# A change to a kernel

A Trainium2 kernel in Tile. Each change is traced through the code before it is run; then its result is given, and at the end why.

## The inputs

The reference program's inputs, by name, type and shape:

~~~text
x: float32 [6250, 64]
src: int32 [206250]
dst: int32 [206250]
edge_attr_64: float32 [206250, 64]
L0_gnn_W3: float32 [128, 64]
L0_gnn_b3: float32 [128]
L0_gnn_W4: float32 [64, 128]
L0_gnn_b4: float32 [64]
L2_gnn_mlp_w1: float32 [64, 64]
L2_gnn_mlp_b1: float32 [64]
L2_gnn_mlp_w2: float32 [64, 64]
L2_gnn_mlp_b2: float32 [64]
L2_gnn_Bw: float32 [64, 64]
L2_gnn_Bb: float32 [64]
L2_gnn_Cw: float32 [64, 64]
L2_gnn_Cb: float32 [64]
L2_gnn_pAw: float32 [64, 64]
L2_gnn_pAb: float32 [64]
L2_gnn_pBw: float32 [64, 64]
L2_gnn_pBb: float32 [64]
~~~

## The kernel

This version passes the check below. Parts that the changes do not touch are left out, as marked.

~~~python
from contextlib import ExitStack
import concourse.bass as bass
import concourse.tile as tile
from concourse import mybir
from concourse.masks import make_identity, make_lower_triangular
from concourse._compat import with_exitstack
F32 = mybir.dt.float32
BF16 = mybir.dt.bfloat16
FP16 = mybir.dt.float16
I32 = mybir.dt.int32
AF = mybir.ActivationFunctionType
OP = mybir.AluOpType
AX = mybir.AxisListType
P = 128
N = 6250
D = 64
NB = 49
NP = NB * P
CB = 7
NC = NB // CB
W = CB * P
E = 206250
J = 8
G = -(-E // (P * J))
# ... lines 25 to 27 left out
NT = 4
# ... lines 29 to 54 left out
):
    nc = tc.nc
    PSUM = bass.MemoryType.PSUM
    const = ctx.enter_context(tc.tile_pool(name="const", bufs=1))
    dram = ctx.enter_context(tc.tile_pool(name="dram", bufs=1, space=bass.MemoryType.DRAM))
# ... lines 60 to 63 left out
    sums = [dram.tile([NP + P, D], F32, name=f"sums{k}") for k in range(NT)]
    Vp_dram = dram.tile([NP, D], F32, name="Vp_dram")
    ident = const.tile([P, P], F32, name="ident")
    make_identity(nc, ident)
    earlier = const.tile([P, P], BF16, name="earlier")
    make_lower_triangular(nc, earlier, val=1.0, diag=False)
    lane = const.tile([P, P], BF16, name="lane")
    nc.gpsimd.iota(lane, pattern=[[1, P]], base=0, channel_multiplier=0,
                   allow_small_or_imprecise_dtypes=True)
    spare_line = const.tile([P, 1], I32, name="spare_line")
    nc.gpsimd.iota(spare_line, pattern=[[1, 1]], base=NA, channel_multiplier=1)
    spare_row = const.tile([P, 1], I32, name="spare_row")
    nc.gpsimd.iota(spare_row, pattern=[[1, 1]], base=NP, channel_multiplier=1)
# ... lines 77 to 80 left out
    X = const.tile([P, NB, D], F32, name="X")
# ... lines 82 to 102 left out
    W3_sb = const.tile([P, D], F32, name="W3_sb")
    nc.scalar.dma_start(W3_sb, W3)
    W4_sb = const.tile([D, P], F32, name="W4_sb")
# ... lines 106 to 112 left out
    BC = const.tile([P, 4 * D], F32, name="BC")
# ... lines 114 to 127 left out
    W3T = const.tile([D, P], F32, name="W3T")
    W4T = const.tile([P, D], F32, name="W4T")
    deg_dst = const.tile([P, NB], F32, name="deg_dst")
# ... lines 131 to 137 left out
    with ExitStack() as ph:
        zpool = ph.enter_context(tc.tile_pool(name="zpool", bufs=1))
        ipool = ph.enter_context(tc.tile_pool(name="ipool", bufs=1))
# ... lines 141 to 160 left out
        T = G * J
        s = src_i.rearrange("p g j -> p (g j)")
        d = dst_i.rearrange("p g j -> p (g j)")
        def ints(name):
            return ipool.tile([P, T], I32, name=name)
# ... lines 166 to 174 left out
        nc.vector.scalar_tensor_tensor(line, s_lo, float(NB), s_hi, op0=OP.mult, op1=OP.add)
        nc.vector.scalar_tensor_tensor(line, chunk, float(NP - 1), line, op0=OP.mult, op1=OP.add)
        nc.vector.scalar_tensor_tensor(line, line, float(CB), d_hi, op0=OP.mult, op1=OP.add)
# ... lines 178 to 182 left out
        digits = {}
        for name, v in (("s_hi", s_hi), ("s_lo", s_lo), ("d_hi", d_hi), ("d_lo", d_lo),
                        ("part", part)):
            digits[name] = ipool.tile([P, T], BF16, name=name + "_b")
# ... lines 187 to 195 left out
            row = bw.tile([P, P * J], I32, name="row")
# ... lines 197 to 201 left out
            before = bw.tile([P, J], I32, name="before")
# ... lines 203 to 227 left out
    node = ctx.enter_context(tc.tile_pool(name="node", bufs=1))
    stat = ctx.enter_context(tc.tile_pool(name="stat", bufs=2))
    def over_features(v, n=NB):
        return v.unsqueeze(2).to_broadcast([P, n, D])
# ... lines 232 to 235 left out
        nc.vector.tensor_scalar(t, deg, float(loops), 1.0, op0=OP.add, op1=OP.max)
# ... lines 237 to 243 left out
    norm0 = inverse_root(deg_dst, 1, "norm0")
    norm1 = inverse_root(deg_src, 0, "norm1")
    norm3 = inverse_root(deg_dst, 0, "norm3")
    def normed(scale=None):
        m = stat.tile([P, NB], F32, name="m")
        nc.vector.tensor_reduce(m, X, axis=AX.X, op=OP.add)
        nc.vector.tensor_scalar_mul(m, m, 1.0 / D)
        H = node.tile([P, NB, D], F32, name="H")
# ... lines 252 to 255 left out
        nc.vector.tensor_reduce(v, q, axis=AX.X, op=OP.add)
        nc.scalar.activation(v, v, AF.Sqrt, bias=eps, scale=1.0 / D)
        nc.vector.reciprocal(v, v)
        nc.vector.scalar_tensor_tensor(H, H, 0.0, over_features(v), op0=OP.max, op1=OP.mult)
# ... lines 260 to 264 left out
    def blocks(c):
        return slice(c * CB, (c + 1) * CB)
# ... lines 267 to 275 left out
        p = psum.tile([P, CB, D], F32, name="p_node")
# ... lines 277 to 287 left out
            p = psum.tile([D, 2, 512], F32, name="p_sum")
# ... lines 289 to 302 left out
            p = psum.tile([D, W], F32, name="p_sum")
# ... lines 304 to 321 left out
    with ExitStack() as ph:
        apool = ph.enter_context(tc.tile_pool(name="apool", bufs=3))
        wpool = ph.enter_context(tc.tile_pool(name="wpool", bufs=2))
        H, U = normed(norm0)
        U2 = node.tile([P, NB, D], F32, name="U", bufs=2)
        with tc.tile_pool(name="ps0", bufs=1, space=PSUM) as psum:
            def hidden(c, y):
                z = wpool.tile([P, CB, D], F32, name="z")
                nc.vector.tensor_add(z, y, U[:, blocks(c), :])
                nc.vector.tensor_mul(z, z, over_features(norm0[:, blocks(c)], CB))
                zT = to_features(wpool, psum, z, 0)
                h = wpool.tile([P, W], F32, name="h")
                p_h = psum.tile([P, W], F32, name="p_h")
                for lo, hi in PIECES:
                    nc.tensor.matmul(p_h[:, lo:hi], W3T, zT[:, lo:hi], start=True, stop=True)
                    nc.scalar.activation(h[:, lo:hi], p_h[:, lo:hi], AF.Relu, bias=b3_c)
                p_v = psum.tile([P, CB, D], F32, name="p_node")
                for k in range(CB):
                    nc.tensor.matmul(p_v[:, k, :], h[:, k * P:(k + 1) * P], W4T,
                                     start=True, stop=True)
                nc.vector.tensor_mul(U2[:, blocks(c), :], p_v,
                                     over_features(norm0[:, blocks(c)], CB))
# ... lines 344 to 351 left out
        H, U = normed(norm1)
        with tc.tile_pool(name="ps1", bufs=1, space=PSUM) as psum:
# ... lines 354 to 358 left out
        H, _ = normed()
        with tc.tile_pool(name="ps2", bufs=2, space=PSUM) as psum:
            for c in range(NC):
                hT = to_features(wpool, psum, H, c)
                aT = wpool.tile([D, W], F32, name="aT")
                for lo, hi in PIECES:
                    p_a = psum.tile([D, 512], F32, name="p_a")
# ... lines 366 to 376 left out
    with ExitStack() as ph:
        mpool = ph.enter_context(tc.tile_pool(name="mpool", bufs=3))
        ps_a = ph.enter_context(tc.tile_pool(name="ps_a", bufs=1, space=PSUM))
        ps_b = ph.enter_context(tc.tile_pool(name="ps_b", bufs=2, space=PSUM))
# ... lines 381 to 387 left out
        def messages(g, v):
# ... lines 389 to 406 left out
            p_bc = ps_b.tile([P, 2, 4, 2, D], F32, name="p_bc", bufs=1)
# ... lines 408 to 414 left out
            gate = mpool.tile([P, J, D], F32, name="gate")
# ... lines 416 to 428 left out
            before = mpool.tile([P, J], I32, name="before")
# ... lines 430 to 433 left out
            p_s = ps_b.tile([P, J, D], F32, name="p_s")
# ... lines 435 to 464 left out
    with ExitStack() as ph:
        apool = ph.enter_context(tc.tile_pool(name="apool", bufs=3))
        wpool = ph.enter_context(tc.tile_pool(name="wpool", bufs=2))
        psum = ph.enter_context(tc.tile_pool(name="ps3", bufs=2, space=PSUM))
        H, U = normed(norm3)
# ... lines 470 to 497 left out
NG = NP // 2
GC = -(-NG // P)
GB = 32
GQ = 2
CW = 448
CS = NP // CW
OF_CHUNK = ((0, 4), (4, CB))
SG = 8
# ... lines 506 to 508 left out
    per = N / E
# ... lines 510 to 517 left out
def fast(ctx, tc, bad, x, src, dst, edge_attr, W3, b3, W4, b4, w1, b1, w2, b2, Bw, Bb, Cw, Cb,
         pAw, pAb, pBw, pBb, out):
    nc = tc.nc
    PSUM = bass.MemoryType.PSUM
    const = ctx.enter_context(tc.tile_pool(name="const", bufs=1))
    dram = ctx.enter_context(tc.tile_pool(name="dram", bufs=1, space=bass.MemoryType.DRAM))
# ... lines 524 to 529 left out
    degs = dram.tile([GC * 2 * P], F32, name="degs")
    Vp_dram = dram.tile([NP, D], F32, name="Vp_dram")
    ident = const.tile([P, P], F32, name="ident")
    make_identity(nc, ident)
    ident_b = const.tile([P, P], BF16, name="ident_b")
    nc.vector.tensor_copy(ident_b, ident)
    twice = const.tile([P, D], F32, name="twice")
# ... lines 537 to 555 left out
    node = ctx.enter_context(tc.tile_pool(name="node", bufs=1, reuse_waits="tile"))
    stat = ctx.enter_context(tc.tile_pool(name="stat", bufs=2, reuse_waits="tile"))
    deg_dst = const.tile([P, NB], F32, name="deg_dst")
    missed = const.tile([P, 3], F32, name="missed")
    def blocks(c):
        return slice(c * CB, (c + 1) * CB)
    def over_features(v, n=CB):
        return v.unsqueeze(2).to_broadcast([P, n, D])
# ... lines 564 to 567 left out
        nc.vector.tensor_scalar(t, deg, float(loops), 1.0, op0=OP.add, op1=OP.max)
# ... lines 569 to 577 left out
        nc.vector.tensor_reduce(m, X_c, axis=AX.X, op=OP.add)
# ... lines 579 to 583 left out
        nc.vector.tensor_reduce(v, q, axis=AX.X, op=OP.add)
        nc.scalar.activation(v, v, AF.Sqrt, bias=eps, scale=1.0 / D)
        nc.vector.reciprocal(v, v)
        nc.vector.scalar_tensor_tensor(h, h, 0.0, over_features(v), op0=OP.max, op1=OP.mult)
    def of_nodes(pool):
        return pool.tile([P, NB, 3, D], BF16, name="U3")
    def split(u, U3, c):
        u3 = U3[:, blocks(c), :, :]
        nc.scalar.activation(u3[:, :, 0, :], u, AF.Copy)
        r = stat.tile([P, CB, D], F32, name="r")
        nc.vector.tensor_sub(r, u, u3[:, :, 0, :])
        nc.scalar.activation(u3[:, :, 1, :], r, AF.Copy)
        nc.vector.tensor_sub(u3[:, :, 2, :], r, u3[:, :, 1, :])
# ... lines 597 to 605 left out
            p = psum.tile([P, 512], F32, name="p_node")
# ... lines 607 to 611 left out
        p = psum.tile([P, 512], F32, name="p_node").rearrange("p (b f) -> p b f", f=D)
# ... lines 613 to 615 left out
    def spread(p, U3, b, at_block, w, first=0, n=NB):
# ... lines 617 to 621 left out
    X = node.tile([P, NB, D], F32, name="X")
    apart = ctx.enter_context(ExitStack())
    early = ExitStack()
    early_pool = early.enter_context(tc.tile_pool(name="early_pool", bufs=1, reuse_waits="tile"))
    def first_stage(ph):
        ipool = ph.enter_context(tc.tile_pool(name="ipool", bufs=1, reuse_waits="tile"))
        rpool = ph.enter_context(tc.tile_pool(name="rpool", bufs=3, reuse_waits="tile"))
        spool = ph.enter_context(tc.tile_pool(name="spool", bufs=3, side="right", reuse_waits="tile"))
        psum = ph.enter_context(tc.tile_pool(name="ps0", bufs=1, space=PSUM, reuse_waits="tile"))
# ... lines 631 to 634 left out
        with tc.tile_pool(name="dpool", bufs=1, reuse_waits="tile") as dpool:
# ... lines 636 to 641 left out
            nc.scalar.dma_start(X, x.rearrange("(b p) f -> p b f", p=P))
# ... lines 643 to 650 left out
            nc.vector.tensor_scalar(beyond, ident[:, P - 1:P], float(2 ** 16), None, op0=OP.mult)
            pads = dst_i[:, K1 - (EP - E):]
            nc.vector.tensor_scalar(pads, pads, beyond, None, op0=OP.add)
# ... lines 654 to 657 left out
            nc.vector.scalar_tensor_tensor(pair[:, :, 0], dst_i, float(NB), hi,
                                           op0=OP.mult, op1=OP.add)
            nc.vector.tensor_copy(pair[:, :, 1], src_i)
            nc.sync.dma_start(pairs[:EP, :].rearrange("(p k) t -> p k t", p=P), pair)
            nc.sync.dma_start(pairs[EP:, :].rearrange("(o e) t -> o (e t)", o=1), none)
        W3_sb = ipool.tile([P, P], F32, name="W3_sb")
        for k in range(2):
            nc.scalar.dma_start(W3_sb[:, k * D:(k + 1) * D], W3)
        W4_sb = ipool.tile([D, P], F32, name="W4_sb")
        nc.scalar.dma_start(W4_sb, W4)
        b3_c = column(b3, 1, "b3_c")
        b4_r = rows(b4, "b4_r")
        W3T = const.tile([P, P], F32, name="W3T")
        W4T = const.tile([P, D], F32, name="W4T")
# ... lines 672 to 677 stand in the diff
        turns = ipool.tile([P, 2 * NB, GQ], BF16, name="turns")
        nc.gpsimd.iota(turns, pattern=[[1, NB], [NB, 2], [0, GQ]], base=0, channel_multiplier=0,
                       allow_small_or_imprecise_dtypes=True)
        begin = ipool.tile([P, GC], F32, name="begin")
        begin_i = ipool.tile([P, GC], I32, name="begin_i")
        exact_i = ipool.tile([P, GC], I32, name="exact_i")
        junk = ipool.tile([P, P], F32, name="junk")
        key = ipool.tile([P, 2, GC * P], BF16, name="key")
        below = ipool.tile([P, 3, GC], F32, name="below")
        opool = ph.enter_context(tc.tile_pool(name="opool", bufs=2, reuse_waits="tile"))
        wpool = ph.enter_context(tc.tile_pool(name="wpool", bufs=1, reuse_waits="tile"))
        H0 = of_nodes(early_pool).rearrange("p b t f -> p (b t f)").bitcast(F32)[
            :, :NB * D].rearrange("p (b f) -> p b f", f=D)
        parts = {}
        def centred(c):
            h, X_c = H0[:, blocks(c), :], X[:, blocks(c), :]
            m = stat.tile([P, CB], F32, name="m")
            nc.vector.tensor_reduce(m, X_c, axis=AX.X, op=OP.add)
            nc.vector.tensor_scalar_mul(m, m, 1.0 / D)
            nc.vector.tensor_sub(h, X_c, over_features(m))
            parts["q", c] = stat.tile([P, CB, D], F32, name="q")
            nc.scalar.activation(parts["q", c], h, AF.Square)
        def deviation(c):
            v = parts["v", c] = stat.tile([P, CB], F32, name="v")
            nc.vector.tensor_reduce(v, parts.pop(("q", c)), axis=AX.X, op=OP.add)
            nc.scalar.activation(v, v, AF.Sqrt, bias=eps, scale=1.0 / D)
        def scaled(c):
            h, v = H0[:, blocks(c), :], parts.pop(("v", c))
            nc.vector.reciprocal(v, v)
            nc.vector.scalar_tensor_tensor(h, h, 0.0, over_features(v), op0=OP.max, op1=OP.mult)
        def scanned(c):
            w = min(max(int(c * 2 * P * E / N / LOOK) - 22, 0), NS - SW)
            nc.vector.tensor_scalar(junk, near[:, w:w + SW], start_of[:, c:c + 1],
                                    float(w - 1), op0=OP.is_lt, op1=OP.add,
# ... lines 712 to 716 left out
        def portions(s):
            lo, hi = OF_CHUNK[s % 2]
            return (hi - lo) * P // 2 // (2 * SG)
        strips = {}
        def one_hots(s, q, n):
            at = (s // 2 * W + OF_CHUNK[s % 2][0] * P) // 2 + q * 2 * SG
            lo = opool.tile([P, GB // GQ, 128, GQ], BF16, name="lo")
            hd = opool.tile([P, GB // GQ, 2 * NB, GQ], BF16, name="hd")
            for t, of, k in ((hd, turns, 0), (lo, count, 1)):
                t = t[:, :n * SG]
                nc.vector.tensor_tensor(
                    t, of.unsqueeze(1).to_broadcast(t.shape),
                    key[:, k, at:at + n * 2 * SG].rearrange("p (h j) -> p h j", j=GQ)
                    .unsqueeze(2).to_broadcast(t.shape),
                    op=OP.is_equal)
            return s, q, n, lo, hd
        def placed(s, q, n, lo, hd):
            if q == 0:
                strips[s] = new_strip()
            for r in range(2 * n):
                p = psum.tile([P, SG, P], F32, name="p_a", bufs=2)
                for j in range(SG):
                    g = r * SG + j
                    nc.tensor.matmul(p[:, j, :2 * NB], lo[:, g // GQ, :, g % GQ],
                                     hd[:, g // GQ, :, g % GQ], start=True, stop=True)
                col = 2 * (q * 2 + r) * SG
                nc.scalar.activation(
                    strips[s][:, :, col:col + 2 * SG].rearrange("p b (j l) -> p b j l", l=2),
                    p[:, :, :2 * NB].rearrange("p j (b l) -> p b j l", l=2), AF.Copy,
                    saturate=False)
                if r % 2:
                    if q + n == portions(s) and r == 2 * n - 1:
                        lo_, hi_ = OF_CHUNK[s % 2]
# ... lines 750 to 758 stand in the diff
        for c in range(NC + 2):
            norms += [(1.4, centred, c)] * (c < NC)
            norms += [(0.6, deviation, c - 1)] * (0 <= c - 1 < NC)
            norms += [(0.8, scaled, c - 2)] * (c >= 2)
        for _, f, *args in norms[:3]:
            f(*args)
        fill += norms[3:]
        for c in range(3):
            scanned(c)
        begun_at(0, 3)
        near_of, run_of, digits_of, credit, singles = {}, {}, {}, 0.0, 0
        for i in range(GC + 7):
            if i < GC:
                near_of[i] = rpool.tile([P, LOOK, 2], F32, name="near2")
                nc.gpsimd.indirect_dma_start(
                    out=near_of[i].rearrange("p e t -> p (e t)"), out_offset=None, in_=pairs[:, :],
                    in_offset=bass.IndirectOffsetOnAxis(ap=begin_i[:, i:i + 1], axis=0))
            if 0 <= i - 2 < GC:
                c = i - 2
                n = rpool.tile([P, 1], F32, name="n")
                nc.vector.tensor_scalar(junk[:, :LOOK], near_of.pop(c)[:, :, 0],
                                        start_of[:, c:c + 1], 0.0,
                                        op0=OP.is_lt, op1=OP.add, accum_out=n)
                nc.vector.tensor_add(exact_i[:, c:c + 1], begin[:, c:c + 1], n)
            if 0 <= i - 3 < GC:
                c = i - 3
                run_of[c] = rpool.tile([P, P, 2], F32, name="run")
# ... lines 786 to 806 stand in the diff
                    for k in range(3):
                        less = rpool.tile([P, 9 * P], BF16, name="less", bufs=2)
                        nc.vector.tensor_scalar(
                            less[:, :(c + 1 - c0) * P], key[:, 0, c0 * P:(c + 1) * P],
                            float(k * NB), None, op0=OP.is_lt)
                        for i_ in range(c0, c + 1):
                            nc.tensor.matmul(p[:, k * 9 + i_ - c0:k * 9 + i_ - c0 + 1],
                                             less[:, (i_ - c0) * P:(i_ - c0 + 1) * P],
                                             count[:, 1, 0:1], start=True, stop=True)
                    nc.vector.tensor_copy(
                        below[:, :, c0:c + 1],
                        p[:, :27].rearrange("p (k i) -> p k i", k=3)[:, :, :c + 1 - c0])
            credit += 1.4
            while credit > 0:
                cost, f, *args = fill.pop(0) if fill else (2.0, whole, 0, singles)
                singles += f is whole
# ... lines 823 to 853 stand in the diff
        units = [(c, d0, min(2, hi - d0), (c * CB + d0 + min(2, hi - d0)) * P // 2 // (2 * SG),
                  2 * c + k)
                 for c in range(NC) for k, (lo, hi) in enumerate(OF_CHUNK)
                 for d0 in range(lo, hi, 2)]
        finished = []
        def convolve():
            for c, d0, m, upto, s in units:
                yield upto
                lo = OF_CHUNK[s % 2][0]
                if c not in zs:
                    zs[c] = wpool.tile([P, CB, D], F32, name="z", bufs=2) if c < NC - 1 else \
                        early_pool.tile([P, CB, D], F32, name="z")
                at = c * CB + d0
                p = psum.tile([P, 512], F32, name="p_sum", bufs=2)
                nc.tensor.matmul(p[:, :m * 3 * D], ident_b,
                                 U3[:, at:at + m, :, :].rearrange("p b t f -> p (b t f)"),
                                 start=True, stop=False)
                for b in range(NB):
                    for d in range(m):
                        nc.tensor.matmul(
                            p[:, d * 3 * D:(d + 1) * 3 * D],
                            strips[s][:, b, (d0 - lo + d) * P:(d0 - lo + d + 1) * P],
                            U3[:, b, :, :].rearrange("p t f -> p (t f)"),
# ... lines 877 to 888 stand in the diff
        def sums(n, built):
            while n > 0 and state["upto"] <= built:
                state["upto"] = next(steps, 10 ** 9)
                state["done"] += 1
                n -= 1
        def hidden(c, wpool, psum):
            z = zs[c]
            nc.vector.tensor_mul(z, z, over_features(norm0[:, blocks(c)]))
            yield
            p_t = psum.tile([P, 512], F32, name="p_node")
            for k in range(4):
                b = min(2 * k, CB - 2)
                nc.tensor.transpose(p_t[:, k * P:(k + 1) * P],
                                    z[:, b:b + 2, :].rearrange("p b f -> p (b f)"), ident)
            zT = wpool.tile([P, 512], F32, name="feat")
            nc.scalar.activation(zT, p_t, AF.Copy)
            yield
            h = wpool.tile([P, 2, 512], F32, name="h")
            for k in range(2):
                p_h = psum.tile([P, 512], F32, name="p_node")
                nc.tensor.matmul(p_h, W3T[k * D:(k + 1) * D, :], zT[k * D:(k + 1) * D, :],
                                 start=True, stop=True)
                nc.scalar.activation(h[:, k, :], p_h, AF.Relu, bias=b3_c)
                yield
            p_v = psum.tile([P, 512], F32, name="p_node").rearrange("p (b f) -> p b f", f=D)
            for b in range(CB):
                k, q = (b % 2, b // 2) if b < CB - 1 else (1, 3)
                nc.tensor.matmul(p_v[:, b, :], h[:, k, q * P:(q + 1) * P], W4T,
# ... lines 917 to 951 stand in the diff
        assert state["upto"] == 10 ** 9 and built == NP // 2 // (2 * SG)
        return norm0, norm3, V3, b4_r, hidden
    with ExitStack() as ph, tc.manual_schedule(
            engines={ET.PE, ET.DVE, ET.Activation, ET.Pool}):
        norm0, norm3, V3, b4_r, hidden = first_stage(ph)
    def normed_and_split(h, U3, c, scale):
        normed(h, X[:, blocks(c), :])
        u = stat.tile([P, CB, D], F32, name="u")
        nc.vector.tensor_mul(u, h, over_features(scale[:, blocks(c)]))
        split(u, U3, c)
    def gather(apool, wpool, psum, U3, then, beside=iter(())):
        zeros = wpool.tile([P, 6 * D], BF16, name="zeros", bufs=1)
        nc.vector.memset(zeros, 0.0)
        for c in range(NC):
            p = [psum.tile([P, 512], F32, name=f"p_acc{q}") for q in range(4)]
            for k in range(NC):
                t = apool.tile([P, CB, W], COUNT, name="piece")
                nc.sync.dma_start(t, A[c][:, blocks(k), :])
                for d in range(CB):
                    if k == 0 and d % 2 == 0:
                        nc.tensor.matmul(p[d // 2][:, :6 * D], ident_b, zeros,
                                         start=True, stop=False)
                    for b in range(CB):
                        nc.tensor.matmul(
                            p[d // 2][:, d % 2 * 3 * D:(d % 2 + 1) * 3 * D],
                            t[:, b, d * P:(d + 1) * P],
                            U3[:, k * CB + b, :, :].rearrange("p t f -> p (t f)"),
                            start=False, stop=(k == NC - 1 and b == CB - 1 and d in (1, 3, 5, 6)))
                for _ in range(2 - (c > 0 or k > 4)):
                    next(beside, None)
            z = wpool.tile([P, CB, D], F32, name="zg")
            for q in range(4):
                n = min(2, CB - 2 * q)
                nc.vector.tensor_reduce(
                    z[:, 2 * q:2 * q + n, :],
                    p[q][:, :n * 3 * D].rearrange("p (d t f) -> p d f t", t=3, f=D),
                    axis=AX.X, op=OP.add)
            then(c, z)
    def prepared(psum):
        cpool = apart.enter_context(tc.tile_pool(name="cpool", bufs=1, side="right", reuse_waits="tile"))
        before = ExitStack()
        tpool = before.enter_context(tc.tile_pool(name="tpool", bufs=1, side="right", reuse_waits="tile"))
# ... lines 994 to 997 left out
        BC = cpool.tile([P, 4 * D], F32, name="BC")
# ... lines 999 to 1002 left out
        bias = tpool.tile([1, 4, 2, D], F32, name="bias")
# ... lines 1004 to 1010 left out
        GH = G // 2
# ... lines 1012 to 1015 left out
        def row(i):
            rows_i.append(tpool.tile([GH, P, J], I32, name="rows_i", bufs=2))
# ... lines 1018 to 1020 left out
        for _ in range(6):
            yield
        for i in range(4):
# ... lines 1024 to 1027 left out
            yield
            for j0 in range(0, J, 4):
                p = psum.tile([P, 4, GH], F32, name="p_turn", bufs=2)
                for j in range(4):
                    nc.tensor.transpose(p[:, j, :], rows_f[:, j0 + j, :], ident[:GH, :GH])
                nc.vector.tensor_copy(halves_of[i][1][:, :, j0:j0 + 4],
                                      p.rearrange("p j g -> p g j"))
                yield
        nc.vector.tensor_copy(bias3[0], bias)
        nc.vector.tensor_sub(rest, bias, bias3[0])
# ... lines 1038 to 1040 left out
        BC_b = cpool.tile([3, 8 * D], BF16, name="BC_b")
        for k in range(3):
            nc.gpsimd.dma_start(BC_b[k:k + 1, :], bias3[k].rearrange("o a b f -> o (a b f)"))
        ones = cpool.tile([3, P], BF16, name="ones")
        nc.vector.memset(ones, 1.0)
        yield
        origin = tpool.tile([P, G], F32, name="origin")
        g0 = 0
        for g in range(1, G + 1):
            if g == G or window(g) != window(g0):
                nc.gpsimd.memset(origin[:, g0:g], float(window(g0) * QN))
                g0 = g
        rel = tpool.tile([P, G, J], F32, name="rel")
        nc.vector.tensor_tensor(rel, dst_g, origin.unsqueeze(2).to_broadcast([P, G, J]),
                                op=OP.subtract)
        yield
        off = tpool.tile([P, G, J], F32, name="off")
        nc.vector.tensor_scalar(off, rel, float(P), None, op0=OP.is_ge)
        nc.vector.tensor_scalar(rel, rel, 0.0, None, op0=OP.is_lt)
        nc.vector.tensor_add(off, off, rel)
        nc.vector.tensor_reduce(missed[:, 1:2], off.rearrange("p g j -> p (g j)"), axis=AX.X,
# ... lines 1062 to 1076 stand in the diff
                     BC, BC_b, ones, src_g, lane, own, count))
    made = []
    with ExitStack() as ph:
        wpool = ph.enter_context(tc.tile_pool(name="wpool", bufs=2, reuse_waits="tile"))
        values = []
        with tc.tile_pool(name="apool", bufs=7, reuse_waits="tile") as apool, \
                tc.tile_pool(name="ps1", bufs=1, space=PSUM, reuse_waits="tile") as psum:
            def convolved(c, z):
                add_whole(z, V3, c)
                nc.vector.tensor_mul(z, z, over_features(norm0[:, blocks(c)]))
                nc.vector.tensor_add(z, z, over_blocks(b4_r, CB))
                nc.vector.tensor_add(X[:, blocks(c), :], X[:, blocks(c), :], z)
                h = wpool.tile([P, CB, D], F32, name="h")
                if c == 0:
                    values.append(of_nodes(node))
                normed_and_split(h, values[0], c, norm3)
            with tc.manual_schedule(engines={ET.PE, ET.DVE}):
                gather(apool, wpool, psum, V3, convolved, (
                    step for steps in (hidden(NC - 1, wpool, psum), prepared(psum))
                    for step in steps))
        U3 = values[0]
# ... lines 1098 to 1101 left out
        with tc.tile_pool(name="apool", bufs=8, reuse_waits="tile") as apool, \
                tc.tile_pool(name="ps2", bufs=1, space=PSUM, reuse_waits="tile") as psum:
            def turned(c, z):
                nc.vector.tensor_mul(z, z, over_features(norm3[:, blocks(c)]))
                nc.vector.tensor_add(X[:, blocks(c), :], X[:, blocks(c), :], z)
                h = wpool.tile([P, CB, D], F32, name="h")
                normed(h, X[:, blocks(c), :])
                p_h = psum.tile([P, 512], F32, name="p_node")
                for k in range(4):
                    b = min(2 * k, CB - 2)
                    nc.tensor.transpose(p_h[:, k * P:(k + 1) * P],
                                        h[:, b:b + 2, :].rearrange("p b f -> p (b f)"), ident)
                hT = wpool.tile([P, 512], F32, name="hT")
                nc.scalar.activation(hT, p_h, AF.Copy)
                p_a = psum.tile([P, 512], F32, name="p_a")
# ... lines 1117 to 1133 left out
    H = late.tile([P, NB, D], F32, name="H")
    U3 = of_nodes(node)
# ... lines 1136 to 1138 left out
    with ExitStack() as ph:
        cpool, w1_d, w2_d, b1_c, b2_c, BC, BC_b, ones, src_g, lane, own, count = made.pop()
        mpool = ph.enter_context(tc.tile_pool(name="mpool", bufs=3, reuse_waits="tile"))
        ps_a = ph.enter_context(tc.tile_pool(name="ps_a", bufs=1, space=PSUM, reuse_waits="tile"))
# ... lines 1143 to 1172 left out
            p = ps_a.tile([P, 4, P], F32, name="p_sum", bufs=2)
# ... lines 1174 to 1184 left out
        def partial(i, s):
            t = held["here", i, s // 2]
            p = ps_a.tile([P, 512], F32, name="p_sum", bufs=2)
# ... lines 1188 to 1190 left out
            def added():
                if i == 0:
                    nc.vector.tensor_copy(Y[:, s, :], p[:, :CW])
                else:
                    nc.vector.tensor_add(Y[:, s, :], Y[:, s, :], p[:, :CW])
# ... lines 1196 to 1221 left out
        def finished(c):
# ... lines 1223 to 1228 left out
            normed_and_split(H[:, blocks(c), :], U3, c, norm3)
            if c < NC - 1:
# ... lines 1231 to 1234 left out
        last = {b: g for g in range(G) for b, _, _ in halves(g)}
        ends = [last[c * CB + CB - 1] for c in range(NC)]
        BC_AT, M_AT, SUM_AT, ADD_AT = 3, 4, 5, 6
        of = [{} for _ in range(G)]
        ends = [e + ADD_AT for e in ends]
        def loaded(g):
            of[g]["e"] = mpool.tile([P, J * D], F32, name="e", bufs=6)
            nc.sync.dma_start(of[g]["e"], edge_attr[g * P * J:(g + 1) * P * J, :].rearrange(
                "(p j) f -> p (j f)", j=J))
        def fetched(g):
            v = of[g]["v"] = mpool.tile([P, J, D], F32, name="v", bufs=4)
            for j in range(J):
                nc.gpsimd.indirect_dma_start(
                    out=v[:, j, :], out_offset=None, in_=Vp_dram[:, :],
                    in_offset=bass.IndirectOffsetOnAxis(ap=src_g[:, g, j:j + 1], axis=0))
        def turned_edges(g):
            p = of[g]["p_e"] = ps_a.tile([P, 512], F32, name="p_e")
            e = of[g].pop("e")
            for k in range(J // 2):
                nc.tensor.transpose(p[:, k * P:(k + 1) * P], e[:, k * P:(k + 1) * P], ident)
        def layer(g, w, x, p):
            of[g][p] = ps_a.tile([P, 512], F32, name=p)
            nc.tensor.matmul(of[g][p], w, of[g].pop(x), start=True, stop=True)
        def evicted(g, p, t, **how):
            of[g][t] = mpool.tile([P, 512], F32, name=t)
            nc.scalar.activation(of[g][t], of[g].pop(p), **how)
        def gates_and_shifts(g):
            p_bc = of[g]["p_bc"] = ps_a.tile([P, J, 2, D], F32, name="p_bc")
            h2 = of[g].pop("h2")
            for b in range(2):
                nc.tensor.matmul(p_bc[:, 4 * b:4 * b + 4].rearrange("p j o f -> p (j o f)"), ones,
                                 BC_b, start=True, stop=False)
                for k in range(2):
                    q = 2 * b + k
# ... lines 1269 to 1300 stand in the diff
                if b in begun:
                    nc.vector.scalar_tensor_tensor(H[:, b, :], r, part, H[:, b, :],
                                                   op0=OP.mult, op1=OP.add)
                else:
                    nc.vector.tensor_scalar(H[:, b, :], r, part, None, op0=OP.mult)
                    begun.add(b)
            return [b // CB for b, _, _ in halves(g) if last[b] == g and b % CB == CB - 1]
        def slot(i):
            def at(later):
                return 0 <= i - later < G
            if i + 4 < G:
                loaded(i + 4)
            if at(3):
                evicted(i - 3, "p_2", "h2", func=AF.Relu, bias=b2_c)
            if at(M_AT):
                gated(i - M_AT)
                clipped(i - M_AT)
            if at(0):
                fetched(i)
                turned_edges(i)
# ... lines 1321 to 1335 stand in the diff
            if at(BC_AT):
                gates_and_shifts(i - BC_AT)
            if at(0):
                evicted(i, "p_e", "eT", func=AF.Copy)
# ... lines 1340 to 1346 stand in the diff
                summed(i - SUM_AT)
            for c in done:
                finished(c)
        for g in range(4):
            loaded(g)
        with tc.manual_schedule(engines={ET.PE, ET.Activation, ET.DVE}):
            for i in range(G + ADD_AT):
                slot(i)
            read_them()
        assert not todo and len(crossings) == 28 * 2 * CB
        nc.vector.tensor_reduce(missed[:, 2:3], unlike, axis=AX.X, op=OP.add)
        ones_c = cpool.tile([P, P], F32, name="ones_c")
        nc.vector.memset(ones_c, 1.0)
        p_m = ps_a.tile([P, 512], F32, name="p_e")
        nc.tensor.matmul(p_m[:, :3], ones_c, missed, start=True, stop=True)
        of_all = cpool.tile([P, 3], F32, name="of_all")
        nc.vector.tensor_scalar(of_all[:, 0:1], p_m[:, 0:1], float(E), None, op0=OP.not_equal)
        nc.vector.tensor_copy(of_all[:, 1:3], p_m[:, 1:3])
# ... lines 1365 to 1368 left out
    with ExitStack() as ph:
        apool = ph.enter_context(tc.tile_pool(name="apool", bufs=6, reuse_waits="tile"))
        wpool = ph.enter_context(tc.tile_pool(name="wpool", bufs=2, reuse_waits="tile"))
        psum = ph.enter_context(tc.tile_pool(name="ps4", bufs=1, space=PSUM, reuse_waits="tile"))
        upool = ph.enter_context(tc.tile_pool(name="upool", bufs=1, reuse_waits="tile"))
        for layer in range(3):
            V3 = of_nodes((upool, node)[layer]) if layer < 2 else None
            def propagated(c, y):
                z = wpool.tile([P, CB, D], F32, name="z")
                s3 = over_features(norm3[:, blocks(c)])
                nc.vector.tensor_mul(z, y, s3)
                if V3 is not None:
                    u = wpool.tile([P, CB, D], F32, name="u")
                    nc.vector.tensor_mul(u, z, s3)
                    split(u, V3, c)
                h = H[:, blocks(c), :]
                nc.vector.tensor_add(h, h, z)
                if V3 is None:
# ... lines 1387 to 1403 left out
                    p = psum.tile([P, 512], F32, name="p_sum", bufs=2)
# ... lines 1405 to 1410 left out
            U3 = V3
def gnn_kernel(tc, *args):
    nc = tc.nc
    with tc.tile_pool(name="verdict", bufs=1) as verdict:
# ... lines 1415 to 1424 left out
def kernel(**inputs):
# ... lines 1426 to 1430 left out
    for name in _INS:
# ... lines 1432 to 1436 left out
        args.append(nc.dram_tensor(f"in_{name}", a.shape, mybir.dt.from_np(a.dtype),
                                   kind="ExternalInput").ap())
    args.append(nc.dram_tensor("out_0", (N, D), F32, kind="ExternalOutput").ap())
# ... lines 1440 to 1443 left out
~~~

## The check

Each version is built for the chip and then run in the instruction-level simulator with its race detector on. The run must end, and the outputs must be finite and agree with the reference within bounds. A version can fail by a data race, a semaphore race, a deadlock, NaN or inf, wrong values, a read of memory that it has not written, or a refusal by the build. The simulator fills memory that was never written with NaN and refuses most reads of bytes that still belong to an earlier tile. Tile gives a tile its slot at its first write; tiles of one tag take their slots in the order in which the code first writes them, while other ready work may be reordered; a deadlock over slots is found when the kernel is built.

## Change 1, to the kernel above

~~~diff
--- before.py
+++ after.py
@@ -672,6 +672,15 @@
         start_of = ipool.tile([P, GC], F32, name="start_of")
         nc.gpsimd.iota(start_of, pattern=[[2 * NB * P, GC]], base=0, channel_multiplier=2 * NB,
                        allow_small_or_imprecise_dtypes=True)
+        minus = ipool.tile([P, GC], F32, name="minus")
+        nc.gpsimd.iota(minus, pattern=[[-2 * NB * P, GC]], base=0, channel_multiplier=-2 * NB,
+                       allow_small_or_imprecise_dtypes=True)
+        deg = ipool.tile([P, 2, 2, GC], F32, name="deg")
+        nc.gpsimd.memset(deg, 0.0)
+        spread_2 = ipool.tile([P, 2, P], F32, name="spread_2")
+        nc.gpsimd.memset(spread_2, 0.0)
+        for k in range(2):
+            nc.gpsimd.tensor_copy(spread_2[:, k, k::2], twice)
         count = ipool.tile([P, 128, GQ], BF16, name="count")
         nc.gpsimd.iota(count, pattern=[[1, 128], [0, GQ]], base=0, channel_multiplier=0,
                        allow_small_or_imprecise_dtypes=True)
@@ -750,9 +759,13 @@
                         nc.sync.dma_start(strip_of(s, slice(0, NB)),
                                           strips[s][:, :, :(hi_ - lo_) * P])
                     yield
+        waiting = []
+        def place():
+            while waiting:
+                for _ in placed(*waiting.pop(0)):
+                    pass
         def whole(s, q):
-            for _ in placed(*one_hots(s, q, 1)):
-                pass
+            waiting.append(one_hots(s, q, 1))
         fill = [(0.4, scanned, c) for c in range(3, 10)] + [(0.3, begun_at, 3, 10)]
         fill += [(0.4, scanned, c) for c in range(10, GC)] + [(0.3, begun_at, 10, GC)]
         norms = []
@@ -786,21 +799,24 @@
                 nc.gpsimd.indirect_dma_start(
                     out=run_of[c].rearrange("p e t -> p (e t)"), out_offset=None, in_=pairs[:, :],
                     in_offset=bass.IndirectOffsetOnAxis(ap=exact_i[:, c:c + 1], axis=0))
+            if 0 <= i - 6 < GC:
+                c = i - 6
+                nc.scalar.activation(key[:, :, c * P:(c + 1) * P],
+                                     digits_of.pop(c)[:, :2 * P].rearrange("p (k s) -> p k s", k=2),
+                                     AF.Copy)
             if 0 <= i - 5 < GC:
                 c = i - 5
                 run = run_of.pop(c)
-                digits = digits_of[c] = rpool.tile([P, 2, P], BF16, name="digits")
-                nc.vector.tensor_scalar(digits[:, 0, :], run[:, :, 0], start_of[:, c:c + 1], None,
-                                        op0=OP.subtract)
+                digits = rpool.tile([P, 2, P], BF16, name="digits")
+                nc.scalar.activation(digits[:, 0, :], run[:, :, 0], AF.Identity,
+                                     bias=minus[:, c:c + 1])
                 nc.scalar.activation(digits[:, 1, :], run[:, :, 1], AF.Copy)
+                p = digits_of[c] = psum.tile([P, 1024], BF16, name="p_dig")
+                for k in range(2):
+                    nc.tensor.transpose(p[:, k * P:(k + 1) * P], digits[:, k, :], ident_b)
+            place()
             if 0 <= i - 6 < GC:
                 c = i - 6
-                p = psum.tile([P, 1024], BF16, name="p_dig")
-                digits = digits_of.pop(c)
-                for k in range(2):
-                    nc.tensor.transpose(p[:, k * P:(k + 1) * P], digits[:, k, :], ident_b)
-                nc.vector.tensor_copy(key[:, :, c * P:(c + 1) * P],
-                                      p[:, :2 * P].rearrange("p (k s) -> p k s", k=2))
                 if c % 9 == 8 or c == GC - 1:
                     c0 = c // 9 * 9
                     p = psum.tile([P, 512], F32, name="p_node")
@@ -823,31 +839,20 @@
                 f(*args)
                 credit -= cost
         assert singles <= portions(0) and not fill
-        deg = ipool.tile([P, 2, GC], F32, name="deg")
-        nc.vector.tensor_sub(deg, below[:, 1:, :], below[:, :2, :])
-        nc.vector.tensor_reduce(missed[:, 0:1], deg.rearrange("p l c -> p (l c)"), axis=AX.X,
-                                op=OP.add)
-        by_col = ipool.tile([GC, P, 2], F32, name="by_col")
+        for h in range(2):
+            at = slice(h * D, (h + 1) * D)
+            nc.vector.tensor_sub(deg[at, :, h, :], below[at, 1:, :], below[at, :2, :])
         p = psum.tile([P, 512], F32, name="p_node")
         for k in range(2):
-            nc.tensor.transpose(p[:GC, k * P:(k + 1) * P], deg[:, k, :], ident)
-        nc.vector.tensor_copy(by_col, p[:GC, :2 * P].rearrange("c (l p) -> c p l", l=2))
-        nc.sync.dma_start(degs.rearrange("(c e) -> c e", c=GC),
-                          by_col.rearrange("c p l -> c (p l)"))
-        by_block = ipool.tile([NB, P], F32, name="by_block")
-        nc.sync.dma_start(by_block, degs[:NP].rearrange("(b p) -> b p", p=P))
+            nc.tensor.matmul(p[:, :2 * GC], spread_2[:, k, :],
+                             deg[:, k].rearrange("p h c -> p (h c)"), start=(k == 0), stop=(k == 1))
         jobs = [(s, q) for s in range(CS) for q in range(portions(s))][singles:]
-        for _ in range(2 + len(jobs) % 2):
+        place()
+        if len(jobs) % 2:
             whole(*jobs.pop(0))
-        p = psum.tile([P, SG, P], F32, name="p_a", bufs=2)
-        nc.tensor.transpose(p[:, 0, :], W3_sb, ident)
-        nc.vector.tensor_copy(W3T, p[:, 0, :])
-        p = psum.tile([P, SG, P], F32, name="p_a", bufs=2)
-        nc.tensor.transpose(p[:, 0, :D], W4_sb, ident[:D, :D])
-        nc.vector.tensor_copy(W4T, p[:, 0, :D])
-        p = psum.tile([P, 512], F32, name="p_node")
-        nc.tensor.transpose(p[:, :NB], by_block, ident[:NB, :NB])
-        nc.vector.tensor_copy(deg_dst, p[:, :NB])
+        for h in range(2):
+            n = (NB + 1 - h) // 2
+            nc.vector.tensor_copy(deg_dst[:, h::2], p[:, h * GC:h * GC + n])
         norm0 = inverse_root(deg_dst, 1, "norm0")
         U3 = of_nodes(node)
         zs = {}
@@ -877,12 +882,17 @@
                             start=False, stop=(b == NB - 1 and d == m - 1))
                         if (b, d) != (NB - 1, m - 1):
                             yield upto
+                owed.append((c, d0, m, p))
+        owed = []
+        def added():
+            for c, d0, m, p in owed:
                 nc.vector.tensor_reduce(
                     zs[c][:, d0:d0 + m, :],
                     p[:, :m * 3 * D].rearrange("p (d t f) -> p d f t", t=3, f=D),
                     axis=AX.X, op=OP.add)
                 if d0 + m == CB:
                     finished.append(c)
+            owed.clear()
         steps = convolve()
         state = {"upto": next(steps), "done": 0}
         total = NB * NB
@@ -917,35 +927,66 @@
                                  start=True, stop=True)
                 if b == CB // 2:
                     yield
+            yield
             nc.vector.tensor_mul(z, p_v[:, :CB, :], over_features(norm0[:, blocks(c)]))
+            nc.scalar.activation(V3[:, blocks(c), 0, :], z, AF.Copy)
             yield
-            split(z, V3, c)
-        built = portions(0) * CS // 2 + portions(1) * CS // 2 - len(jobs)
+            r = stat.tile([P, CB, D], F32, name="r")
+            nc.vector.tensor_sub(r, z, V3[:, blocks(c), 0, :])
+            nc.scalar.activation(V3[:, blocks(c), 1, :], r, AF.Copy)
+            yield
+            nc.vector.tensor_sub(V3[:, blocks(c), 2, :], r, V3[:, blocks(c), 1, :])
+        built = portions(0) * CS // 2 + portions(1) * CS // 2 - len(jobs) - len(waiting)
+        us = {}
+        for c in range(NC + 2):
+            if c < NC:
+                us[c] = wpool.tile([P, CB, D], F32, name="z", bufs=2)
+                nc.vector.tensor_mul(us[c], H0[:, blocks(c), :], over_features(norm0[:, blocks(c)]))
+                nc.scalar.activation(U3[:, blocks(c), 0, :], us[c], AF.Copy)
+            if 0 <= c - 1 < NC:
+                r = us["r", c - 1] = stat.tile([P, CB, D], F32, name="r")
+                nc.vector.tensor_sub(r, us.pop(c - 1), U3[:, blocks(c - 1), 0, :])
+                nc.scalar.activation(U3[:, blocks(c - 1), 1, :], r, AF.Copy)
+            if c >= 2:
+                nc.vector.tensor_sub(U3[:, blocks(c - 2), 2, :], us.pop(("r", c - 2)),
+                                     U3[:, blocks(c - 2), 1, :])
+                if c == 2 and waiting:
+                    place()
+                    built += 1
+                sums(2 * CB, built)
         ready = one_hots(*jobs[0], 2)
-        for c in range(NC):
-            u = wpool.tile([P, CB, D], F32, name="z", bufs=2)
-            nc.vector.tensor_mul(u, H0[:, blocks(c), :], over_features(norm0[:, blocks(c)]))
-            split(u, U3, c)
-            sums(2 * CB, built)
+        nc.vector.tensor_reduce(missed[:, 0:1], deg.rearrange("p l h c -> p (l h c)"), axis=AX.X,
+                                op=OP.add)
+        p = psum.tile([P, SG, P], F32, name="p_a", bufs=2)
+        nc.tensor.transpose(p[:, 0, :], W3_sb, ident)
+        nc.vector.tensor_copy(W3T, p[:, 0, :])
+        p = psum.tile([P, SG, P], F32, name="p_a", bufs=2)
+        nc.tensor.transpose(p[:, 0, :D], W4_sb, ident[:D, :D])
+        nc.vector.tensor_copy(W4T, p[:, 0, :D])
         V3 = of_nodes(early_pool)
         norm3 = inverse_root(deg_dst, 0, "norm3")
         layers, at = [], 0
+        def layer_step():
+            while finished and finished[0] < NC - 1:
+                layers.append(hidden(finished.pop(0), wpool, psum))
+            if layers and next(layers[0], "end") == "end":
+                layers.pop(0)
         for k in range(0, len(jobs), 2):
             coming = one_hots(*jobs[k + 2], 2) if k + 2 < len(jobs) else None
             for _ in placed(*ready):
-                built += 1
+                added()
                 at += 1
                 left = max(len(jobs) + 5 - at, 1)
                 sums(-(-(total - state["done"]) // left), built)
-                while finished and finished[0] < NC - 1:
-                    layers.append(hidden(finished.pop(0), wpool, psum))
-                if at % 3 == 0 and layers and next(layers[0], "end") == "end":
-                    layers.pop(0)
+                built += 1
+                if at % 2 == 0:
+                    layer_step()
             ready = coming
         while state["done"] < total:
+            added()
             sums(14, built)
-            if layers and next(layers[0], "end") == "end":
-                layers.pop(0)
+            layer_step()
+        added()
         for steps_ in layers:
             for _ in steps_:
                 pass
@@ -1062,15 +1103,15 @@
                                 op=OP.add)
         yield
         nc.vector.tensor_scalar(dst_g, dst_g, P - 1, None, op0=OP.bitwise_and)
-        lane = cpool.tile([P, G, J], BF16, name="lane")
+        lane = cpool.tile([P, G, J], F32, name="lane")
         nc.vector.tensor_copy(lane, dst_g)
         own = cpool.tile([P, P // QN, 2], F32, name="own")
         nc.vector.memset(own[:, :, 0], 0.0)
         for q in range(P // QN):
             nc.vector.memset(own[q * QN:(q + 1) * QN, :q + 1, 0], 1.0)
         nc.vector.tensor_scalar(own[:, :, 1], own[:, :, 0], -1.0, 1.0, op0=OP.mult, op1=OP.add)
-        count = cpool.tile([P, P, J], BF16, name="count")
-        nc.gpsimd.iota(count, pattern=[[1, P], [0, J]], base=0, channel_multiplier=0,
+        count = cpool.tile([P, P], BF16, name="count")
+        nc.gpsimd.iota(count, pattern=[[1, P]], base=0, channel_multiplier=0,
                        allow_small_or_imprecise_dtypes=True)
         before.close()
         made.append((cpool, w1_d, w2_d, b1_c, b2_c,
@@ -1269,32 +1310,38 @@
                     nc.tensor.matmul(p_bc[:, 2 * q:2 * q + 2].rearrange("p j o f -> p (j o f)"),
                                      h2[:, q * P:(q + 1) * P], BC, start=False, stop=(k == 1))
         def gated(g):
-            gate = of[g]["gate"] = mpool.tile([P, J, D], F32, name="gate")
-            nc.scalar.activation(gate, of[g]["p_bc"][:, :, 0, :], AF.Sigmoid)
+            gate = of[g]["p_bc"][:, :, 0, :]
+            nc.scalar.activation(gate, gate, AF.Sigmoid)
         def clipped(g):
             m = of[g]["m"] = mpool.tile([P, J, D], F32, name="m")
-            nc.vector.tensor_mul(m, of[g].pop("gate"), of[g].pop("v"))
-            nc.vector.tensor_add(m, m, of[g].pop("p_bc")[:, :, 1, :])
+            p_bc = of[g].pop("p_bc")
+            nc.vector.tensor_mul(m, p_bc[:, :, 0, :], of[g].pop("v"))
+            nc.vector.tensor_add(m, m, p_bc[:, :, 1, :])
             nc.vector.tensor_scalar_max(m, m, EPS)
         def squared(g):
-            m = of[g]["m"]
+            m = of[g].pop("m")
             m3 = of[g]["m3"] = mpool.tile([P, J, 3, D], BF16, name="m3")
+            p_m = of[g]["p_m"] = ps_a.tile([P, 512], F32, name="p_sum", bufs=2).rearrange(
+                "p (j f) -> p j f", f=D)
             nc.scalar.activation(m3[:, :, 0, :], m, AF.Square)
-            nc.scalar.activation(m, m, AF.Square)
+            nc.scalar.activation(p_m, m, AF.Square)
         def compared_nodes(g):
-            to = of[g]["to"] = mpool.tile([P, P, J], BF16, name="to")
-            nc.vector.tensor_tensor(
-                to, count, lane[:, g, :].unsqueeze(1).to_broadcast([P, P, J]), op=OP.is_equal)
+            to = of[g]["to"] = mpool.tile([P, J, P], BF16, name="to")
+            for j in range(J):
+                nc.vector.tensor_scalar(to[:, j, :], count, lane[:, g, j:j + 1], None,
+                                        op0=OP.is_equal)
         def summed(g):
-            p = of[g]["p_s"] = ps_a.tile([P, 512], F32, name="p_s")[:, :3 * D]
+            of[g]["p_s"] = ps_a.tile([P, 512], F32, name="p_s")
+            p = of[g]["p_s"][:, :3 * D]
             m3, to = of[g].pop("m3"), of[g].pop("to")
             for j in range(J):
-                nc.tensor.matmul(p, to[:, :, j], m3[:, j].rearrange("p t f -> p (t f)"),
+                nc.tensor.matmul(p, to[:, j, :], m3[:, j].rearrange("p t f -> p (t f)"),
                                  start=(j == 0), stop=(j == J - 1))
         begun = set()
         def added_to_nodes(g):
-            r = mpool.tile([P, D], F32, name="r_s")
-            nc.vector.tensor_reduce(r, of[g].pop("p_s").rearrange("p (t f) -> p f t", f=D),
+            p = of[g].pop("p_s")
+            r = p[:, 3 * D:4 * D]
+            nc.vector.tensor_reduce(r, p[:, :3 * D].rearrange("p (t f) -> p f t", f=D),
                                     axis=AX.X, op=OP.add)
             for k, (b, q0, q1) in enumerate(halves(g)):
                 part = own[:, q1 if k else q0, k:k + 1]
@@ -1321,15 +1368,14 @@
             read_them()
             if at(1):
                 layer(i - 1, w1_d, "eT", "p_1")
-            if at(M_AT):
-                squared(i - M_AT)
             n = -(-len(todo) // max(min(k for k in ends if k >= i) + 1 - i, 1))
             some_of(n - n // 2)
             if at(M_AT):
+                squared(i - M_AT)
                 compared_nodes(i - M_AT)
-                m, m3 = of[i - M_AT].pop("m"), of[i - M_AT]["m3"]
-                nc.vector.tensor_sub(m, m, m3[:, :, 0, :])
-                nc.scalar.activation(m3[:, :, 1, :], m, AF.Copy)
+                p_m, m3 = of[i - M_AT].pop("p_m"), of[i - M_AT]["m3"]
+                nc.vector.tensor_sub(p_m, p_m, m3[:, :, 0, :])
+                nc.scalar.activation(m3[:, :, 1, :], p_m, AF.Copy)
             done = added_to_nodes(i - ADD_AT) if at(ADD_AT) else []
             if at(2):
                 layer(i - 2, w2_d, "h1", "p_2")
@@ -1340,7 +1386,7 @@
             if at(1):
                 evicted(i - 1, "p_1", "h1", func=AF.Relu, bias=b1_c)
             if at(M_AT):
-                nc.vector.tensor_sub(m3[:, :, 2, :], m, m3[:, :, 1, :])
+                nc.vector.tensor_sub(m3[:, :, 2, :], p_m, m3[:, :, 1, :])
             read_them()
             some_of(n // 2)
             if at(SUM_AT):
~~~

### Trace

1. Hunks in order.
- Adds `minus` (negative iota), `deg` [P,2,2,GC], and `spread_2` built from `twice`.
- `whole` queues one-hots in `waiting`; `place` emits them.
- The digit subtraction moves to ScalarE; `p_dig` is written at i-5 and copied to `key` at i-6.
- `deg_dst` comes from two matmuls into `p_node`; the DRAM trip through `degs` goes.
- The `p_sum` reduce is deferred through `owed` and `added`.
- `hidden` gains yields, the `U3` split is pipelined, the W3T/W4T transposes move, `built += 1` follows `sums`.
- `lane` becomes F32, `count` becomes [P,P].
- The gate is computed in place in `p_bc`; `p_m` takes tag `p_sum`; `to` is [P,J,P]; `r` lives in `p_s`.
- The last two hunks move `squared` after `some_of` and read `p_m`.

2. `minus`. GC = ceil(3136/128) = 25. The extreme value is -(12544·24 + 98·127) = -313502, exact in fp32. Identity with bias `minus[:, c:c + 1]` gives `run - start_of`, the old value, again written as BF16.

3. Can the single `p_dig` slot block? At i=5 the transposes write it for c=0. At i=6 the `key` copy of c=0 stands before `psum.tile(... "p_dig")` for c=1. At i=30 the copy of c=24 runs and nothing new is allocated. The reader always precedes the next writer, and `less` reads `key` after the copy in the same trip.

4. Does `waiting` outgrow `opool` (bufs=2)? Fill costs 22·0.4 + 0.6 + (19.6 − 3.4) = 25.6. Credit is 32·1.4 = 44.8. Nine singles leave 1.2, so singles = 10, within portions(0) = 16. A single costs 2.0 against 1.4 per trip, so at most one is queued before the next `place()`. Jobs: 7·(16+12) − 10 = 186, even, so `waiting` is empty after the final `place()` and `built` = 10. `ready` and `coming` then hold the two slots.

5. Degrees. The old path stored `degs[c·256 + 2p + l]`, so the block is 2c + (p ≥ 64) and the lane is 2(p mod 64) + l. The new code writes `deg[at, :, h, :]` for half h over a memset of zeros. `spread_2[p, k, 2j+k] = twice[p, j]`. The lines that fill `twice` are left out; with two stacked identities the matmul sends p to lane 2(p mod 64)+k, column h·25+c. `start=(k == 0)` opens one group over 50 columns. `deg_dst[:, 0::2]` has 25 columns and n = 25; `[:, 1::2]` has 24 and n = 24. Both SBUF inputs of each `tensor_sub` start on the same partition. The `missed` sum only gains zeros.

6. Pipelined split. `us[c]` (tag `z`, 2 slots) is written at c and last read at c+1, before `us[c+2]` is written. `r` (stat, 2 slots) is written at c+1 and last read at c+2, after the next `r` is written: two live, which fits. Does `sums(14, built)` read unwritten `U3`? The first unit has upto = 2·128/2/16 = 8 ≤ 10. At c=2 all three parts of chunk 0 are written, and the 14 steps read blocks 0..6. At c=5 they read blocks 21..27, chunk 3, finished on the line above. At c=8 they read 42..48; step 98 appends to `owed` and yields upto = 16. `owed` is bound before `next(steps)`. `zs[0]` is first written in `added()`, after every `us` tile is read.

7. Can a third `p_sum` tile be written before the first is reduced? `added()` runs ahead of every `sums` call, and the shortest unit has 49 steps. The step count starts at ceil(2303/190) = 13; at `at` = 183 about 147 steps remain over 8, giving 19. Staying under 49, one call finishes at most one unit and opens the next in the other slot. The final `added()` drains the last unit. `built` ends at 10 + 186 = 196 and `done` at 7·343 = 2401, as the assert requires. Passing `built` before the increment only delays reads of `strips`.

8. `zs` slots. `hidden(c)` now needs 9 steps, and `z` is last read at step 8. A chunk spans about 28 values of `at`, which is 14 `layer_step` calls. `zs[c+2]` is first written more than 343 steps after chunk c finishes, so `z` is already free. Only `layers[0]` advances, so `p_node` and `r` have one holder. W3T and W4T are written before any `hidden` starts.

9. Is `V3` chunk 6 complete before `gather` reads it at c=0, k=6? `next(beside)` runs twice for k=0..4 and once for k=5: 11 calls. The last `tensor_sub` into `V3[..., 2, :]` is emitted at call 9, two calls ahead of need.

10. Edge-stage operands. The sigmoid writes fp32 in place into `p_bc`. The Trainium skill, PSUM — Partial Sum Buffer, states that ScalarE and VectorE may write 4-byte types to PSUM and that a VectorE instruction may take at most one tensor input from PSUM. `tensor_mul(m, p_bc[...0...], v)`, `tensor_add(m, m, p_bc[...1...])`, `tensor_sub(p_m, p_m, m3...)`, `tensor_sub(m3[:, :, 2, :], p_m, ...)` and `scalar_tensor_tensor(H, r, part, H)` each have one. `clipped(i-4)` precedes `gates_and_shifts(i-3)`, whose `start=True` matmul rewrites each bank. `r` occupies columns 192..255 of `p_s`, apart from the matmul's 0..191, and is written by the reduce before it is read. ScalarE and VectorE accesses to one tile are ordered by Tile's dependencies. `to[p, j, n]` is 1 where n equals `lane[p, g, j]`, matching `to[:, j, :]` as the stationary operand.

11. `p_m` shares two `p_sum` slots with `partial` and the crossings. It is written after `some_of(n - n // 2)` and released before the second `read_them()`. A deadlock needs two unread `p_sum` tiles out of that first `some_of`. `some_of`, `read_them` and the size of `todo` are left out. No new tag is added, so `ps_a` keeps p_e, p_1, p_2, p_s, two banks of p_bc and two of p_sum: 8 banks.

12. SBUF. `lane` grows by 3232 bytes and `count` shrinks by 1792, net 1440. `gate` frees 6144. The first stage changes by under 1 KiB. The total cannot be formed from the printed lines.

13. Weighing. No printed line yields a certain fault: slot orders, read-before-write counts and operand rules all close. The open items are the `p_sum` sharing in step 11, which would show as a deadlock at build, and the SBUF margin. The riskiest new access that can be traced is the early `U3` read in `sums(2 * CB, built)`, closed by the `tensor_sub` into `U3[:, blocks(c - 2), 2, :]` just above it. The version is expected to pass.

Verdict before the run: it passes the check (chance of passing: 74 in 100).

### Result

The version passed the check. It also gave the right result on a Trainium2 chip.

## Why change 1 passed

A near version failed with a data race:

~~~text
PsumBankConflict: PSUM bank conflict (core 0): PE WRITE(p_node_1055) and the earlier PE WRITE(p_node_1055) both use PSUM bank 1, partitions 0-31, and nothing orders them: the earlier instruction is PE instruction #540 and engine PE is only synchronized with PE instructions through #538. PSUM collision: two Tensor Engine matmuls from different row tiles (stationary operands at SBUF partitions 0 and 64, tiling mode 64x128) write the same PSUM bank quadrant (partitions 0-127 and 0-127) without ordering. The PE array runs different row tiles of one tiling mode concurrently; on trn2 this is NRT error 1004 (PSUM_COLLISION) at 4 or more fp32 columns per matmul and silently wrong sums at 1-2 columns [cut]
~~~

From that version to this one:

~~~diff
--- before.py
+++ after.py
@@ -676,4 +676,6 @@
         nc.gpsimd.iota(minus, pattern=[[-2 * NB * P, GC]], base=0, channel_multiplier=-2 * NB,
                        allow_small_or_imprecise_dtypes=True)
+        deg = ipool.tile([P, 2, 2, GC], F32, name="deg")
+        nc.gpsimd.memset(deg, 0.0)
         spread_2 = ipool.tile([P, 2, P], F32, name="spread_2")
         nc.gpsimd.memset(spread_2, 0.0)
@@ -838,11 +840,11 @@
                 credit -= cost
         assert singles <= portions(0) and not fill
-        deg = ipool.tile([P, 2, GC], F32, name="deg")
-        nc.vector.tensor_sub(deg, below[:, 1:, :], below[:, :2, :])
+        for h in range(2):
+            at = slice(h * D, (h + 1) * D)
+            nc.vector.tensor_sub(deg[at, :, h, :], below[at, 1:, :], below[at, :2, :])
         p = psum.tile([P, 512], F32, name="p_node")
-        for h in range(2):
-            for k in range(2):
-                nc.tensor.matmul(p[:, h * GC:(h + 1) * GC], spread_2[h * D:(h + 1) * D, k, :],
-                                 deg[h * D:(h + 1) * D, k, :], start=(k == 0), stop=(k == 1))
+        for k in range(2):
+            nc.tensor.matmul(p[:, :2 * GC], spread_2[:, k, :],
+                             deg[:, k].rearrange("p h c -> p (h c)"), start=(k == 0), stop=(k == 1))
         jobs = [(s, q) for s in range(CS) for q in range(portions(s))][singles:]
         place()
@@ -954,5 +956,5 @@
                 sums(2 * CB, built)
         ready = one_hots(*jobs[0], 2)
-        nc.vector.tensor_reduce(missed[:, 0:1], deg.rearrange("p l c -> p (l c)"), axis=AX.X,
+        nc.vector.tensor_reduce(missed[:, 0:1], deg.rearrange("p l h c -> p (l h c)"), axis=AX.X,
                                 op=OP.add)
         p = psum.tile([P, SG, P], F32, name="p_a", bufs=2)
~~~

The most fragile place is the pair of matmuls that builds `deg_dst` in one `p_node` tile. The near version sliced its operands by half, `spread_2[h * D:(h + 1) * D, k, :]` and `deg[h * D:(h + 1) * D, k, :]`. With D = 64 the stationary operand started at partition 0 for h=0 and at partition 64 for h=1: the message's "stationary operands at SBUF partitions 0 and 64, tiling mode 64x128". The halves wrote columns 0..24 and 25..49 of one bank on partitions 0-127, unordered.

The rule comes from the message and from the Trainium skill, PSUM — Partial Sum Buffer, which agree: two TensorE writes from different row tiles must not use one bank at the same time, and software has to keep them apart.

This version closes it with `nc.tensor.matmul(p[:, :2 * GC], spread_2[:, k, :], ...)`. Both matmuls contract over all 128 partitions, so there is no row tiling. The halves are separated in the data instead: `deg[at, :, h, :]` fills column group h only on that half's partitions, and `nc.gpsimd.memset(deg, 0.0)` makes the other half add zero. The 64-row matmuls in `hidden` also start at partitions 0 and 64, but each takes its own `p_h` tile, and the `Relu` reads the first before the single `p_node` slot is rewritten.

The trace in hindsight. Step 5 covered the deciding lines: it followed the zeroed `deg`, the index map and the single group over 50 columns. It never asked whether the operands form different row tiles on one bank, the fault of the near version, so that risk was closed without being named. Step 13 ranked the early `U3` read as riskiest instead. Step 7 is false where it says that `added()` runs ahead of every `sums` call: the seven `sums(2 * CB, built)` calls of the split loop have no `added()` before them. Its conclusion holds, because those calls make 98 steps, exactly the first unit, and the next unit is opened only after the first `added()` of the `jobs` loop. Step 5 rested on a guess about `twice`; step 11 rested on the left-out `some_of` and `read_them`; step 12 could not form the SBUF total. The pass settles all three: the values agree, the `p_sum` slots do not deadlock, and the space fits.

To carry over. When a change adds matmuls that write one PSUM tile, check the start partition and row count of each stationary operand: slices starting at 0 and 64 are different row tiles and, in one tiling mode, must not write the same PSUM bank quadrant unordered, while a 128-row contraction over zero-filled data has no such pair.
